# A change to a kernel

A Trainium2 kernel in raw Bass. Each change is traced through the code before it is run; then its result is given, and at the end why.

## The inputs

From the reference program:

~~~python
kernel_name = 'mk_adaln_d1_jaxref_r2_1c199f'
~~~

The reference program's inputs, by name, type and shape:

~~~text
L0_attn_x: float32 [1, 8192, 512]
L0_attn_Wq: float32 [1024, 512]
L0_attn_Wk: float32 [1024, 512]
L0_attn_Wv: float32 [1024, 512]
L0_attn_Wo: float32 [512, 1024]
L0_attn_Wg: float32 [1024, 512]
L0_attn_Wog: float32 [1024, 512]
L0_attn_Wd: float32 [16, 512]
L0_attn_bd: float32 [16]
L0_attn_norm_w: float32 [1024]
L0_ffn_W_r: float32 [512, 512]
L0_ffn_W_k: float32 [512, 512]
L0_ffn_W_v: float32 [512, 512]
L0_ffn_mu_r: float32 [512]
L0_ffn_mu_k: float32 [512]
L0_c: float32 [1, 512]
L0_wmod: float32 [512, 3072]
~~~

## The kernel

This version passes the check below. Parts that the changes do not touch are left out, as marked.

~~~python
from contextlib import ExitStack
import concourse.bass as bass
from concourse import mybir
F32 = mybir.dt.float32
F32R = mybir.dt.float32r
ALU = mybir.AluOpType
ACT = mybir.ActivationFunctionType
P = 128
DM = 512
HID = 1024
H = 16
DH = HID // H
TOK = 8192
CH = 128
NC = 2
T = NC * CH
NT = TOK // T
KD = DM // P
NP = HID // P
# ... lines 20 to 22 left out
def hold(eng, sem, value):
    if isinstance(value, int) and value <= 0:
        return
    eng.wait_ge(sem, value)
def signals(nc, ctx, prefix, names):
    return {n: ctx.enter_context(nc.semaphore(f"{prefix}_{n}")) for n in names.split()}
def three_passes(nc, out, w_hi, w_lo, x_hi, x_lo, first, last):
    nc.tensor.matmul(out, w_hi, x_hi, start=first, stop=False)
    nc.tensor.matmul(out, w_hi, x_lo, start=False, stop=False)
    return nc.tensor.matmul(out, w_lo, x_hi, start=False, stop=last)
def norm_parts(nc, ctx, name, sets):
    n = {"s": signals(nc, ctx, name, "x stats mv var_eps rstd xn")}
    for part, shape in (("x", [P, NC, DM]), ("stats", [P, sets, NC, 6]), ("mv", [P, sets, NC, 2]),
                        ("var_eps", [P, sets, NC]), ("rstd", [P, sets, NC])):
        n[part] = ctx.enter_context(nc.sbuf_tensor(f"{name}_norm_{part}", shape, F32))
    return n
def prepare(nc, t, jobs, name, norm=None, x_first=None, first=None):
    NS, NB = 4, 4
    is_mod = [len(job) == 2 for job in jobs]
    before = lambda flags, n: sum(flags[:n])
    banks_before = lambda n: 4 * (n - before(is_mod, n))
    with ExitStack() as ctx:
        stage = [ctx.enter_context(nc.sbuf_tensor(f"{name}_stage{n}", [P, 4, 512], F32)) for n in range(NS)]
        sums = ctx.enter_context(nc.sbuf_tensor(f"{name}_sums", [P, 2, 512], F32))
        bank = [ctx.enter_context(nc.psum_tensor(f"{name}_ps{n}", [P, 512], F32)) for n in range(NB)]
# ... lines 48 to 50 left out
        loaded = [ctx.enter_context(nc.semaphore(f"{name}_loaded{n}")) for n in range(NS)]
# ... lines 52 to 58 left out
        block = ctx.enter_context(nc.Block())
# ... lines 60 to 143 left out
        def _(dve):
# ... lines 145 to 163 left out
            for n, job in enumerate(jobs):
# ... lines 165 to 182 left out
                if is_mod[n]:
                    m = before(is_mod, n)
                    dve.wait_ge(loaded[n % NS], 16 * (n // NS + 1))
                    for k in range(KD):
                        rows, weight = stage[n % NS][:, k, :], t["silu_c"][:, k:k + 1]
# ... lines 188 to 190 left out
                            nc.vector.tensor_scalar(sums[:, m % 2, :], rows, weight, None, ALU.mult).then_inc(s["sum"], 1)
# ... lines 192 to 202 left out
                for k, (hi, lo, col_scale) in enumerate(job[2]):
                    m = banks_before(n) + k
                    dve.wait_ge(s["hi"], m + 1)
                    if col_scale is None:
                        nc.vector.tensor_tensor(lo, bank[m % NB][:, :], hi.bitcast(F32),
                                                ALU.subtract).then_inc(s["lo"], 1)
                    else:
                        nc.vector.scalar_tensor_tensor(out=lo, in0=bank[m % NB][:, :], scalar=col_scale,
                                                       in1=hi.bitcast(F32), op0=ALU.mult,
                                                       op1=ALU.subtract).then_inc(s["lo"], 1)
                if n == 1 and first:
# ... lines 214 to 217 left out
                    nc.vector.tensor_tensor(t["wd_lo"][:, :, :], wd_t, t["wd_hi"][:, :, :].bitcast(F32), ALU.subtract)
                    vecs = wd_ps[:, KD * H:KD * H + NV]
                    nc.vector.tensor_copy(t["mu"][:, :, :],
                                          vecs[:, 0:2 * KD].rearrange("p (m k) -> p m k", m=2)).then_inc(s["mu"], 1)
# ... lines 222 to 279 stand in the diff
USES += [(kind, b) for b in range(5, NP) for kind in KINDS] + [("v", 4), ("v", 5)]
BY_ACT = [u for u in USES if u[0] != "k"]
NU, NA = len(USES), len(BY_ACT)
# ... lines 283 to 289 stand in the diff
        def ps(name, shape):
            return ctx.enter_context(nc.psum_tensor(name, shape, F32))
        x = norm["x"]
        hT, h_hi, h_lo = h_parts
# ... lines 294 to 316 left out
        m_rows = sb("m_rows", [P, KD, 512])
# ... lines 318 to 324 left out
        psO = [psP[:, :, e, :] for e in range(2)]
        psH = [psP[:, :, 2 + e, :] for e in range(2)]
        psM = psP[:, 1, 2, 0:KD]
        psJ = [ps(f"psJ{n}", [P, 512]) for n in range(2)]
        psT = ps("psT", [P, 2, T])
        psX = ps("psX", [P, 2, NC, P])
        psN = psT[0:2 * NC * H, 0, 0:CH]
        psC = psT[:, 1, NC * H:5 * NC * H]
        s = signals(nc, ctx, "a", "xT hT h_hi h_lo h_kept zb softin e1 l soft g_raw cum w_new n_turned n_out n_rows "
                 "m_sum m_read m_out gate cur proj by_act k e mask score prob kT kw inc mid state held qg gla o_part o zero")
        s.update(norm["s"])
# ... lines 336 to 346 stand in the diff
                i, u = i - 1, u + NU
                if isinstance(i, int) and i < 0:
                    return
            kind, b = USES[u]
            if kind == "k":
                hold(eng, s["k"], NP * i + b + 1)
# ... lines 353 to 366 left out
        def grow_rows(sp, i, p):
            hold(sp, s["qg"], NP * i + p - 1)
            sp.dma_start(grown[:, p % 2, :],
                         cum_b[i, 1, 2 * p:2 * p + 2, :].unsqueeze(1).to_broadcast([2, DH, T])
                         ).then_inc(grow[p % 2], 16)
        m_buffer = [m_rows, cum_rows[:, :, :, :].rearrange("p a b t -> p a (b t)")]
        m_loaded = [ctx.enter_context(nc.semaphore(f"m_loaded{n}")) for n in range(2)]
        def load_mod(sp, m):
            hold(sp, s["m_sum"], KD * (m - 1))
# ... lines 376 to 390 stand in the diff
                        sp.dma_start(h_v[i, :, part, :, :], h[:, :, :].bitcast(F32)).then_inc(s["h_kept"], 16)
                if not gla and d == 1:
                    for m in range(2, len(MODS)):
                        load_mod(sp, m)
                if prep > 1 and d == (1 if gla else 2):
                    sp.wait_ge(s["xT"], KD * (i + 2))
                    sp.dma_start(x[:, :, :], x_v[i + 2]).then_inc(s["x"], 16)
# ... lines 398 to 400 left out
                if gla and d < 2:
                    for p in (2 * d, 2 * d + 1):
                        spread_rows(sp, j, p + 4)
                if gla and d > 0:
                    store_o(sp, j, 2 * d - 2)
                    store_o(sp, j, 2 * d - 1)
# ... lines 407 to 417 stand in the diff
                sp.wait_ge(s["n_out"], i + 1)
                for b in range(2):
                    sp.dma_start(cum_v[i, :, b, :, :], cum_out[:, b * DH:(b + 1) * DH]).then_inc(s["n_rows"], 16)
# ... lines 421 to 426 left out
        @block.sync
        def _(sp):
            sp.wait_ge(s["xT"], KD)
            sp.dma_start(x[:, :, :], x_v[1]).then_inc(s["x"], 16)
            load_mod(sp, 0)
# ... lines 432 to 439 stand in the diff
            store_o(sp, NT - 1, NP - 2)
            store_o(sp, NT - 1, NP - 1)
            for n in range(2):
                sp.wait_ge(store[n], 16 * NP // 2 * NT)
            sp.wait_ge(s["h_kept"], 32 * NT)
        def project(i, kind, b, pe, turns_decay=False, ready=None, turned=None):
            u = USES.index((kind, b))
            bank = psJ[u % 2]
            evacuated(pe, i, u - 2)
            for k in range(KD):
# ... lines 450 to 455 left out
                if kind == "v":
                    c, at, n = (b // 2, b % 2 * VZ, VZ) if b < 4 else (b - 4, 0, 512)
# ... lines 458 to 463 left out
                if k == 0 and turns_decay:
                    nc.tensor.transpose(psN, w_new[:, 0:2, :].rearrange("p a b -> p (a b)"),
                                        t["ident"][:, :]).then_inc(s["n_turned"], 1)
# ... lines 467 to 473 left out
                    last = nc.tensor.transpose(psX[:, e, c, :], kg[:, 2 * d + e, c * CH:(c + 1) * CH], t["ident"][:, :])
            last.then_inc(s["kT"], 1)
        def turn_x(pe, n, half):
# ... lines 477 to 482 left out
            for k in range(2):
                for c in range(NC):
                    at = (2 * half + k) * P
                    last = nc.tensor.transpose(psT[:, k, c * CH:(c + 1) * CH], x[:, c, at:at + P], t["ident"][:, :])
# ... lines 487 to 520 left out
        def add_kv(pe, d):
            for e in range(2):
                p = 2 * d + e
                for c in range(NC):
                    for b in range(2):
                        for h in range(2):
                            r, rows = slice(h * DH, (h + 1) * DH), slice(b * DH, (b + 1) * DH)
# ... lines 528 to 531 left out
        def scores(pe, d):
            for e in range(2):
                p = 2 * d + e
                for c in range(NC):
                    for b in range(2):
                        for h in range(2):
                            r, rows = slice(h * DH, (h + 1) * DH), slice(b * DH, (b + 1) * DH)
                            at = slice(c * CH + b * DH, c * CH + (b + 1) * DH)
                            last = nc.tensor.matmul(psS[e][rows, h, c * DH:(c + 1) * DH], kg[r, p, at], q[r, p, at],
                                                    start=True, stop=True, tile_position=(h * DH, b * DH))
            last.then_inc(s["score"], 1)
        def finish_mod(pe, m):
            pe.wait_ge(s["m_sum"], KD * (m + 1))
            hold(pe, s["m_out"], m)
            for b in range(KD):
# ... lines 547 to 553 stand in the diff
                behind = (j, d + 1) if gla and d + 1 < ND else (i, 0) if proj and d + 1 == ND else None
                follows = d > 0 or not opens
# ... lines 556 to 559 left out
                if gla and d == 0:
                    project(j, "v", 4, pe)
                    project(j, "v", 5, pe)
                if not gla and 2 * d in MOD_STEPS:
                    finish_mod(pe, MOD_STEPS.index(2 * d))
                if prep and (d == 0 if gla else d in (1, 2)):
                    turn_x(pe, i + 1, 0 if gla else d - 1)
# ... lines 567 to 572 stand in the diff
                    last = nc.tensor.matmul(psC[:, 2 * NC * H:4 * NC * H], t["ones"][:, :],
                                            g_half[:, :, :].rearrange("p b n -> p (b n)"), start=True, stop=True)
                    last.then_inc(s["cum"], 1)
                if proj and (d > 0 or not gla):
                    project(i, "g", 2 * d, pe, ready=ready if gla else None)
                elif gla:
# ... lines 579 to 584 stand in the diff
                        add_held(pe)
                    add_kv(pe, d)
                    scores(pe, d)
                if proj and gla and d == 0:
# ... lines 589 to 599 stand in the diff
                        pe.wait_ge(s["w_new"], i + 1)
# ... lines 601 to 604 left out
                    if not gla and 2 * d + 1 in MOD_STEPS:
# ... lines 606 to 608 left out
                    project(i, "k", 2 * d + 1, pe, turned=behind)
        @block.tensor
        def _(pe):
            turn_x(pe, 0, 0)
            turn_x(pe, 0, 1)
# ... lines 614 to 624 stand in the diff
        def affine_h(act, n, half):
# ... lines 626 to 628 left out
            for k in (2 * half, 2 * half + 1):
                nc.scalar.activation(hT[:, k, :], psT[:, k % 2, :], ACT.Identity, bias=t["mod"][:, SA, k:k + 1],
                                     scale=t["ca1"][:, k:k + 1]).then_inc(s["hT"], 1)
        def round_h(act, i):
            act.wait_ge(s["hT"], KD * (i + 1))
            hold(act, s["proj"], NU * i)
            hold(act, s["h_kept"], 32 * i)
            for k in range(KD):
                nc.scalar.copy(h_hi[:, k, :], hT[:, k, :]).then_inc(s["h_hi"], 1)
        def copy_v(act, i, b):
            bank = psJ[USES.index(("v", b)) % 2]
# ... lines 640 to 649 left out
        def copy_g(act, i, b):
            act.wait_ge(s["proj"], proj_done(i, ("g", b)))
            hold(act, s["k"], NP * i + b - 1)
            nc.scalar.activation(gate[:, b % 2, :], psJ[USES.index(("g", b)) % 2][:, 0:T], ACT.Tanh,
                                 scale=0.5).then_inc(s["by_act"], 1)
# ... lines 655 to 659 left out
        def copy_q(act, i, b):
# ... lines 661 to 663 left out
            nc.scalar.copy(q[:, b, :], psJ[USES.index(("q", b)) % 2][:, 0:T]).then_inc(s["by_act"], 1)
# ... lines 665 to 670 left out
        def keep_state(act, j, d):
            m = ND * j + d
            hold(act, s["gla"], m)
            for e in range(2):
                p = 2 * d + e
                hold(act, s["state"], NP * (j - 1) + p + 1)
                nc.scalar.copy(held[:, e, :], state[:, p, :]).then_inc(s["held"], 1)
        def copy_o(act, j, d):
# ... lines 679 to 686 stand in the diff
            hold(act, s["gla"], n // 2 if isinstance(n, int) else ND * j + p // 2)
            if p == 0:
                act.wait_ge(s["cur"], j + 1)
            for c in range(NC):
                for h in range(2):
# ... lines 692 to 706 stand in the diff
                    keep_state(act, j, d)
                    if d == 0:
                        copy_v(act, j, 5)
                    if d > 0 or not opens:
                        copy_o(act, j if d else j - 1, (d - 1) % ND)
                    if proj and d == 0:
                        copy_g(act, i, 0)
                    decays(act, j, 2 * d)
                if proj:
# ... lines 716 to 726 stand in the diff
                            copy_v(act, i, b)
                    copy_g(act, i, 2 * d + 1)
                    if d == 2:
                        softplus(act, i)
                    copy_q(act, i, 2 * d + 1)
                if prep and d in ((0, 1) if gla else (1, 2)):
                    affine_h(act, i + 1, d if gla else d - 1)
        @block.scalar
        def _(act):
            affine_h(act, 0, 0)
            affine_h(act, 0, 1)
# ... lines 738 to 749 stand in the diff
            for c in range(NC):
# ... lines 751 to 758 left out
            nc.vector.tensor_scalar(var_eps[:, :], mv[:, :, 1], LN_EPS, None, ALU.add).then_inc(s["var_eps"], 1)
        def norm_x(dve, n):
            dve.wait_ge(s["rstd"], n + 1)
            for c in range(NC):
                nc.vector.tensor_scalar(x[:, c, :], x[:, c, :], mv[:, c, 0:1], rstd[:, c:c + 1], ALU.subtract,
                                        ALU.mult).then_inc(s["xn"], 1)
        def rest_h(dve, i, k):
            dve.wait_ge(s["h_hi"], KD * i + k + 1)
            nc.vector.tensor_tensor(h_lo[:, k, :], hT[:, k, :], h_hi[:, k, :].bitcast(F32),
                                    ALU.subtract).then_inc(s["h_lo"], 1)
        def gate_k(dve, i, b):
            dve.wait_ge(s["by_act"], act_done(i, ("g", b)))
# ... lines 771 to 795 left out
        def weigh_mod(dve, m):
            dve.wait_ge(m_loaded[m % 2], 16 * (m // 2 + 1))
            hold(dve, s["m_read"], m)
            for k in range(KD):
                rows, weight = m_buffer[m % 2][:, k, :], t["silu_c"][:, k:k + 1]
                if k == 0:
                    nc.vector.tensor_scalar(m_sums[:, :], rows, weight, None, ALU.mult).then_inc(s["m_sum"], 1)
                else:
                    dve.wait_ge(s["m_sum"], KD * m + k)
                    nc.vector.scalar_tensor_tensor(out=m_sums[:, :], in0=rows, scalar=weight, in1=m_sums[:, :],
                                                   op0=ALU.mult, op1=ALU.add).then_inc(s["m_sum"], 1)
        def keep_mod(dve, m):
# ... lines 808 to 813 left out
            if v in (GA, GB):
# ... lines 815 to 819 left out
                nc.vector.tensor_scalar(sign[:, 3, :], sign[:, 0, :], -1.0, None, ALU.add).then_inc(s["gate"], 1)
                dve.wait_ge(s["gate"], 3 * m + 2)
                nc.vector.tensor_tensor(t["ga" if v == GA else "gb"][:, :], sign[:, 2, :], sign[:, 3, :],
                                        ALU.mult).then_inc(s["gate"], 1)
                dve.wait_ge(s["gate"], 3 * m + 3)
# ... lines 825 to 833 stand in the diff
                p = 2 * d + e
                n = NP * j + p
                dve.wait_ge(s["held"], n + 1)
                for m in range(4):
# ... lines 838 to 841 left out
                    nc.vector.scalar_tensor_tensor(out=into, in0=mid[:, e, m - 1, :] if m else state[:, p, :],
                                                   scalar=w_all[:, c, b, p:p + 1], in1=psK[e][:, b, c, :], op0=ALU.mult,
                                                   op1=ALU.add).then_inc(done, 1)
        def weigh_scores(dve, j, d):
            for e in range(2):
                dve.wait_ge(s["e"], NP * j + 2 * d + e + 1)
                pr = prob[:, e, :, :].rearrange("p (h c) t -> p h (c t)", h=2)
                nc.vector.tensor_tensor(pr, pr, psS[e], ALU.mult).then_inc(s["prob"], 1)
        def add_bias(dve, i):
            dve.wait_ge(s["by_act"], act_done(i, ("v", 3)))
            nc.vector.tensor_tensor(zt[:, 1, :, :], zt[:, 0, :, :],
                                    t["bd"][:, :].unsqueeze(1).to_broadcast([P, NC, H]),
                                    ALU.add).then_inc(s["zb"], 1)
            dve.wait_ge(s["zb"], i + 1)
            nc.vector.scalar_tensor_tensor(out=zt[:, 2, :, :], in0=zt[:, 1, :, :], scalar=-1.0,
                                           in1=zt[:, 1, :, :], op0=ALU.mult, op1=ALU.min).then_inc(s["softin"], 1)
        def log_decay(dve, i):
# ... lines 859 to 862 left out
            for b in range(2):
                rows = slice(b * DH, (b + 1) * DH)
# ... lines 865 to 881 left out
        def dve_first(dve, i):
# ... lines 883 to 886 left out
            for b in range(NP):
# ... lines 888 to 898 left out
                if b == 6:
# ... lines 900 to 906 stand in the diff
                    for k in range(KD):
                        rest_h(dve, i, k)
                if proj and d > 0:
# ... lines 910 to 915 stand in the diff
                    gate_k(dve, i, 2 * d)
                if proj and d == 3:
                    keep_rows(dve, i)
                if d > 0:
                    sum_o(dve, j, d - 1)
                weigh_scores(dve, j, d)
                if prep > 1 and d == 2:
                    norm_stats(dve, i + 2)
                if prep > 1 and d == 3:
                    norm_x(dve, i + 2)
                if proj and d == 2:
                    add_bias(dve, i)
# ... lines 928 to 936 stand in the diff
                gate_k(dve, i, NP - 1)
        @block.vector
        def _(dve):
# ... lines 940 to 942 left out
            for b in range(2):
                rows = slice(b * DH, (b + 1) * DH)
                nc.vector.tensor_scalar(later[rows, :], t["upto"][rows, rows], -1.0, -1.0e30, ALU.add, ALU.mult)
            nc.vector.memset(state[:, :, :], 0.0).then_inc(s["zero"], 1)
# ... lines 947 to 958 stand in the diff
            nc.gpsimd.tensor_tensor(rstd[:, :], var_eps[:, :], t["minus_half"][:, 0:NC], ALU.pow).then_inc(s["rstd"], 1)
        def mask_rows(pool, i, p):
            pool.wait_ge(spread[p % 4], 32 * (NP // 4 * i + p // 4 + 1))
            hold(pool, s["mask"], NP * i + p)
            nc.gpsimd.tensor_tensor(tick[:, 1:2], t["zeros"][:, :], t["zeros"][:, :], ALU.mult)
# ... lines 964 to 976 stand in the diff
                    rsqrt(pool, i + 2)
        @block.gpsimd
        def _(pool):
# ... lines 980 to 991 stand in the diff
        def ps(name, shape):
            return ctx.enter_context(nc.psum_tensor(name, shape, F32))
        h_hi, h_lo = h_next
        sb("o_filler", [P, 80])
        o = sb("o_cols", [P, NP, T])
        og = sb("og", [P, 2, 2, T])
# ... lines 998 to 1019 left out
        psT = ps("psT2", [P, KD, T])
# ... lines 1021 to 1032 left out
        block = ctx.enter_context(nc.Block())
# ... lines 1034 to 1041 left out
        def sp_tile(sp, i, att, ffn, prep):
            j = i - 1
            if att:
                hold(sp, s["keep"], i)
                sp.dma_start(x1[:, :, :], x_v[i]).then_inc(s["xb"], 16)
            if prep:
                sp.wait_ge(s["og"], 4 * (i + 1))
                load_h(sp, i + 1)
            if prep:
                sp.wait_ge(s["zl"], 4 * (i + 1))
                load_o(sp, i + 1)
            if ffn:
                for c in range(NC):
                    sp.wait_ge(s["fin"], NC * j + c + 1)
                    sp.dma_start(out_v[j, :, c, :], r[:, c, :]).then_inc(s["store"], 16)
# ... lines 1057 to 1066 left out
        def turn(pe, src, sem):
            for k in range(KD):
                for c in range(NC):
                    last = nc.tensor.transpose(psT[:, k, c * CH:(c + 1) * CH], src[:, c, k * P:(k + 1) * P],
                                               t["ident"][:, :])
                last.then_inc(sem, 1)
        def rows_product(bank, a_hi, a_lo, w, c, half, blocks, ready=()):
# ... lines 1074 to 1085 left out
        def pe_end(pe, j):
            pe.wait_ge(s["xr"], j + 1)
            pe.wait_ge(s["relu"], KD * j)
            for c in range(NC):
                rows_product(psW[c], *rows_end, W["r"], c, 0, KD).then_inc(s["rr"], 1)
# ... lines 1091 to 1099 left out
            for c in range(NC):
                ready = [(k, pe, s["ka"], KD * j + k + 1) for k in range(KD)]
                rows_product(psR[c], *acts_end, W["v2"], c, 0, KD, ready if c == 0 else ()).then_inc(s["kv"], 1)
        def pe_tile(pe, i, att, ffn, prep, behind=False):
# ... lines 1104 to 1109 stand in the diff
                    if n < 2:
                        hold(pe, s["relu"], KD * (i - 1))
                    else:
                        pe.wait_ge(s["sg"], 4 * i + n - 1)
                    for b in range(2 * n, 2 * n + 2):
                        for k in range(KD):
                            wh, wl = (a[:, k, b * P:(b + 1) * P] for a in W["og"])
                            last = three_passes(nc, psG[n % 2][:, b % 2 * T:(b % 2 + 1) * T], wh, wl, h_hi[:, k, :],
                                                h_lo[:, k, :], k == 0, k == KD - 1)
                    last.then_inc(s["og"], 1)
            if ffn and behind:
                turn_x2(pe, j)
            if att:
                pe.wait_ge(s["sum1"], i + 1)
                hold(pe, s["fin1"], NC * j)
                for c in range(NC):
                    last = nc.tensor.matmul(psR[0][:, c:c + 1], sq[:, 0, c * CH:(c + 1) * CH], t["ones"][:, 0:1],
# ... lines 1127 to 1136 stand in the diff
                hold(pe, s["fin1"], NC * j)
                for c in range(NC):
                    rows_product(psR[c], ra_hi, ra_lo, W["r"], c, 0, KD).then_inc(s["rr"], 1)
            if att and not prep:
                turn_x2(pe, i)
            if ffn:
                pe.wait_ge(s["xk"], j + 1)
                pe.wait_ge(s["x1"], NC * (i + 1) if att else NC * i)
# ... lines 1145 to 1152 left out
                for c in range(NC):
                    ready = [(k, pe, s["ka"], KD * j + k + 1) for k in range(KD)]
                    rows_product(psR[c], ra_hi, ra_lo, W["v2"], c, 0, KD, ready if c == 0 else ()).then_inc(s["kv"], 1)
        @block.tensor
        def _(pe):
# ... lines 1158 to 1163 left out
        def act_tile(act, i, att, ffn, prep):
# ... lines 1165 to 1317 left out
                nc.vector.tensor_copy(h2[:, :, 0:1], h2[:, :, T:T + 1]).then_inc(s["last"], 1)
# ... lines 1319 to 1357 left out
        def pool_tile(pool, i, att, ffn, prep):
            if att:
                pool.wait_ge(s["sq"], 2 * (i + 1))
                nc.gpsimd.tensor_tensor(sq[:, 0:4, :], sq[:, 0:4, :], sq[:, 4:8, :], ALU.add).then_inc(s["sum4"], 1)
                pool.wait_ge(s["sum4"], i + 1)
                nc.gpsimd.tensor_tensor(sq[:, 0:2, :], sq[:, 0:2, :], sq[:, 2:4, :], ALU.add).then_inc(s["sum2"], 1)
                pool.wait_ge(s["sum2"], i + 1)
                nc.gpsimd.tensor_tensor(sq[:, 0, :], sq[:, 0, :], sq[:, 1, :], ALU.add).then_inc(s["sum1"], 1)
                rsqrt(pool, 1, i, s["ve3"], s["rstd3"])
                rsqrt(pool, 0, i, s["ve2"], s["rstd2"])
# ... lines 1368 to 1374 left out
def adaln_gla_block(nc, x, wq, wk, wv, wo, wg, wog, wd, bd, norm_w, w_r, w_k, w_v, mu_r, mu_k, c, wmod, out):
    o_dram = nc.dram_tensor("o_dram", (NT, P, NP, T), F32).ap()
    x_v = x.rearrange("a (i c p) d -> (a i) p c d", c=NC, p=CH)
    out_v = out.rearrange("a (i c p) d -> (a i) p c d", c=NC, p=CH)
    cum_dram = nc.dram_tensor("cum_dram", (NT, 2 * H, T), F32).ap()
    cum_v = cum_dram.rearrange("i (a c) (b d t) -> i a b c d t", c=1, b=2, d=NC)
    cum_b = cum_dram.rearrange("i (a h) t -> i a h t", a=2)
    h_dram = nc.dram_tensor("h_dram", (NT, P, 2, KD * T), F32).ap()
    h_v = h_dram.rearrange("i p a (k t) -> i p a k t", k=KD)
    o_v = o_dram.rearrange("i p b (c t) -> i p b c t", c=NC)
    with ExitStack() as ctx:
        t = {}
        for name, shape, dt in (
            ("ones", [P, P], F32), ("ident", [P, P], F32), ("upto", [P, P], F32), ("after", [P, P], F32),
            ("zeros", [P, 1], F32), ("minus_half", [P, 4], F32), ("bd", [P, H], F32),
            ("mu", [P, 2, KD], F32), ("one_minus_mu", [P, 2, KD], F32), ("norm_w", [P, NP], F32),
            ("silu_c", [P, KD], F32), ("mod", [P, 6, KD], F32), ("ca1", [P, KD], F32), ("cb1", [P, KD], F32),
            ("ga", [P, KD], F32), ("gb", [P, KD], F32),
# ... lines 1393 to 1396 left out
        wmod_v = wmod.rearrange("(p t) (v n) -> v p t n", t=KD, v=6)
        def pair(ctx2, name, blocks, width):
            return [ctx2.enter_context(nc.sbuf_tensor(f"w_{name}_{part}", [P, blocks, width], F32R))
                    for part in ("hi", "lo")]
        def rows(w, n):
            return w.rearrange("(n r p) d -> n p r d", r=4, p=P)[n]
        with ExitStack() as first:
            W = {name: pair(first, name, KD, HID) for name in "qgk"}
            W["v0"] = pair(first, "v0", KD, 512 + H)
            norm = norm_parts(nc, first, "an", 1)
            first.enter_context(nc.sbuf_tensor("a_filler", [P, 8], F32))
            W["v1"] = pair(first, "v1", KD, 512)
            t["wd_hi"], t["wd_lo"] = (a[:, :, 512:512 + H] for a in W["v0"])
            h_parts = [first.enter_context(nc.sbuf_tensor(name, [P, KD, T], dt))
                       for name, dt in (("hT", F32), ("h_hi", F32R), ("h_lo", F32R))]
            jobs = []
            for name, w in (("q", wq), ("g", wg), ("k", wk), ("v", wv)):
                for n in range(2):
                    half = t["half"][:, 0:1] if name == "k" else None
                    into, at = (W[f"v{n}"], 0) if name == "v" else (W[name], n * 512)
                    cols = [(*(a[:, k, at:at + 512] for a in into), half) for k in range(KD)]
                    jobs.append((rows(w, n), None, cols))
                if name == "g":
                    jobs += [(wmod_v[v], v) for v in (SA, CA)]
            prepare(nc, t, jobs, "p", norm, x_v[0], small)
        with ExitStack() as second:
# ... lines 1423 to 1446 stand in the diff
def kernel(**inputs):
    import numpy as _np
# ... lines 1449 to 1453 left out
    for name in _INS:
        a = _np.ascontiguousarray(inputs[name])
        arrays[f"in_{name}_dram"] = a
        args.append(nc.dram_tensor(f"in_{name}_dram", a.shape, _mybir.dt.from_np(a.dtype), kind="ExternalInput").ap())
# ... lines 1458 to 1461 left out
~~~

## The check

Each version is built for the chip and then run in the instruction-level simulator with its race detector on. The run must end, and the outputs must be finite and agree with the reference within bounds. A version can fail by a data race, a semaphore race, a deadlock, NaN or inf, wrong values, a read of memory that it has not written, or a refusal by the build. The simulator fills memory that was never written with NaN and refuses most reads of bytes that still belong to an earlier tile. The race detector takes semaphore waits and drains, with what follows from them, as order. Queue order serves between TensorE's matmuls and transposes, except in the row-tile case below; on another engine it does not order a compute instruction's write after an earlier compute instruction's read, whatever the distance. It also counts as data races, when nothing orders them, two engines on one PSUM bank and 32-partition quadrant, reads included; two matmuls from different row tiles of one tiling mode into one bank and quadrant; and two Pool instructions in which different Q7 cores both read or both write the same 16 partitions, the cores being counted from each operand's start partition. A wait on an engine's compute instruction covers its earlier compute instructions. Most reads of SBUF or PSUM bytes last written under another tensor's name are refused, padding included.

## Change 1, to the kernel above

~~~diff
--- before.py
+++ after.py
@@ -222,58 +222,6 @@
                     nc.vector.tensor_copy(t["norm_w"][:, :], vecs[:, 2 * KD:])
                     dve.wait_ge(s["mu"], 1)
                     nc.vector.tensor_scalar(t["one_minus_mu"][:, :, :], t["mu"][:, :, :], -1.0, 1.0, ALU.mult, ALU.add)
-def weight_steps(nc, t, jobs, s, loaded, stage, scaled, bank):
-    NS, NB = len(stage), len(bank)
-    scales = [job[1] is not None for job in jobs]
-    scaled_before = lambda n: sum(scales[:n])
-    def load(eng, n):
-        if n >= NS and scales[n - NS]:
-            eng.wait_ge(s["scaled"], scaled_before(n - NS + 1))
-        elif n >= NS:
-            eng.wait_ge(s["read"], n - NS + 1)
-        eng.dma_start(stage[n % NS][:, :, :], jobs[n][0]).then_inc(loaded[n % NS], 16)
-    def scale(pool, n):
-        earlier = [m for m in range(n) if scales[m]]
-        pool.wait_ge(loaded[n % NS], 16 * (n // NS + 1))
-        if earlier:
-            pool.wait_ge(s["read"], earlier[-1] + 1)
-        for r in range(4):
-            last = nc.gpsimd.tensor_scalar(scaled[:, r, :], stage[n % NS][:, r, :], jobs[n][1][:, r:r + 1],
-                                           1.0, ALU.mult, ALU.mult)
-        last.then_inc(s["scaled"], 1)
-    def turn(pe, n):
-        if scales[n]:
-            pe.wait_ge(s["scaled"], scaled_before(n + 1))
-        else:
-            pe.wait_ge(loaded[n % NS], 16 * (n // NS + 1))
-        src = scaled if scales[n] else stage[n % NS]
-        for k in range(4):
-            hold(pe, s["lo"], 4 * n + k - NB + 1)
-            for r in range(4):
-                last = nc.tensor.transpose(bank[(4 * n + k) % NB][:, r * P:(r + 1) * P], src[:, r, k * P:(k + 1) * P],
-                                           t["ident"][:, :])
-            last.then_inc(s["turned" if k < 3 else "read"], 1)
-    def round_hi(act, n):
-        for k, (hi, _, col_scale) in enumerate(jobs[n][2]):
-            src = bank[(4 * n + k) % NB]
-            if k < 3:
-                act.wait_ge(s["turned"], 3 * n + k + 1)
-            else:
-                act.wait_ge(s["read"], n + 1)
-            if col_scale is None:
-                nc.scalar.copy(hi, src[:, :]).then_inc(s["hi"], 1)
-            else:
-                nc.scalar.activation(hi, src[:, :], ACT.Copy, scale=col_scale).then_inc(s["hi"], 1)
-    def rest_lo(dve, n):
-        for k, (hi, lo, col_scale) in enumerate(jobs[n][2]):
-            src = bank[(4 * n + k) % NB]
-            dve.wait_ge(s["hi"], 4 * n + k + 1)
-            if col_scale is None:
-                nc.vector.tensor_tensor(lo, src[:, :], hi.bitcast(F32), ALU.subtract).then_inc(s["lo"], 1)
-            else:
-                nc.vector.scalar_tensor_tensor(out=lo, in0=src[:, :], scalar=col_scale, in1=hi.bitcast(F32),
-                                               op0=ALU.mult, op1=ALU.subtract).then_inc(s["lo"], 1)
-    return load, scale, turn, round_hi, rest_lo
 KINDS = "gqk"
 VZ = (512 + H) // 2
 USES = [(kind, b) for b in range(5) for kind in KINDS] + [("v", b) for b in range(4)]
@@ -283,7 +231,7 @@
 ND = NP // 2
 MODS = (GA, GB, SB, CB)
 MOD_STEPS = (1, 2, 4, 6)
-def attention_pass(nc, t, W, norm, h_parts, next_jobs, stage, h_next, h_loaded, wmod_v, x_v, o_v, h_v, cum_v, cum_b):
+def attention_pass(nc, t, W, norm, h_parts, chunks, w_loads, h_next, h_loaded, wmod_v, x_v, o_v, h_v, cum_v, cum_b):
     with ExitStack() as ctx:
         def sb(name, shape, dt=F32):
             return ctx.enter_context(nc.sbuf_tensor(name, shape, dt))
@@ -336,11 +284,12 @@
         store = [ctx.enter_context(nc.semaphore(f"a_store{n}")) for n in range(2)]
         spread = [ctx.enter_context(nc.semaphore(f"a_spread{n}")) for n in range(4)]
         grow = [ctx.enter_context(nc.semaphore(f"a_grow{n}")) for n in range(2)]
-        w_bank = [psJ[0], psJ[1], psT[:, :, :].rearrange("p k t -> p (k t)")]
-        load_w, scale_w, turn_w, round_w, rest_w = weight_steps(
-            nc, t, next_jobs, signals(nc, ctx, "w", "turned hi lo scaled read"),
-            [ctx.enter_context(nc.semaphore(f"w_loaded{n}")) for n in range(len(stage))], stage, m_rows, w_bank)
-        NW = len(next_jobs)
+        w_bank = psT[:, :, :].rearrange("p k t -> p (k t)")
+        w_raw = m_rows[:, 0, :].rearrange("p (r d) -> p r d", r=4)
+        w_hi, w_lo = (m_rows[:, n, :] for n in (2, 3))
+        o_buffer = [o, m_rows[:, 1, :].rearrange("p (e h t) -> p e h t", e=2, h=NC)]
+        s.update({f"w_{n}": sem for n, sem in signals(nc, ctx, "w", "raw scaled turned hi lo kept").items()})
+        scaled_before = lambda n: sum(chunk[1] is not None for chunk in chunks[:n])
         block = ctx.enter_context(nc.Block())
         def evacuated(eng, i, u):
             if u < 0:
@@ -376,15 +325,22 @@
             sp.dma_start(m_buffer[m % 2][:, :, :], wmod_v[MODS[m]]).then_inc(m_loaded[m % 2], 16)
         def store_o(sp, j, p):
             sp.wait_ge(s["o"], NP * j + p + 1)
-            sp.dma_start(o_v[j, :, p, :, :], o[:, p % 2, :, :]).then_inc(store[p % 2], 16)
-        def sp_tile(sp, i, gla, proj, prep, opens=False):
+            sp.dma_start(o_v[j, :, p, :, :], o_buffer[p // 2 % 2][:, p % 2, :, :]).then_inc(store[p % 2], 16)
+        def load_chunk(sp, n):
+            hold(sp, s["w_turned"], n)
+            sp.dma_start(w_raw, chunks[n][0]).then_inc(s["w_raw"], 16)
+        def keep_chunk(sp, n):
+            sp.wait_ge(s["w_lo"], n + 1)
+            for part, rows in enumerate((w_hi, w_lo)):
+                sp.dma_start(chunks[n][2][part], rows).then_inc(s["w_kept"], 16)
+        def sp_tile(sp, i, gla, proj, prep, opens=False, chunk=None):
             j = i - 1
             for d in range(ND):
                 if not proj and d == 0:
                     sp.wait_ge(s["proj"], NU * NT)
                     sp.wait_ge(s["h_kept"], 32 * NT)
-                    load_w(sp, 0)
-                    load_w(sp, 1)
+                    for part, h in enumerate(h_next):
+                        sp.dma_start(h[:, :, :].bitcast(F32), h_v[0, :, part, :, :]).then_inc(h_loaded, 16)
                 if proj and d == 0:
                     sp.wait_ge(s["h_lo"], KD * (i + 1))
                     for part, h in enumerate((h_hi, h_lo)):
@@ -407,11 +363,10 @@
                 elif gla and not opens:
                     store_o(sp, j - 1, NP - 2)
                     store_o(sp, j - 1, NP - 1)
-                if not proj and d == 0:
-                    load_w(sp, 2)
-                if not proj and d == 3:
-                    for part, h in enumerate(h_next):
-                        sp.dma_start(h[:, :, :].bitcast(F32), h_v[0, :, part, :, :]).then_inc(h_loaded, 16)
+                if chunk is not None and d == 0:
+                    load_chunk(sp, chunk)
+                if chunk is not None and d == 2:
+                    keep_chunk(sp, chunk)
             if not gla:
                 sp.wait_ge(s["m_sum"], KD * len(MODS))
             if proj:
@@ -432,8 +387,8 @@
             load_mod(sp, 1)
             sp_tile(sp, 0, False, True, 2)
             sp_tile(sp, 1, True, True, 2, True)
-            with sp.Fori(2, NT - 2) as i:
-                sp_tile(sp, i, True, True, 2)
+            for i in range(2, NT - 2):
+                sp_tile(sp, i, True, True, 2, False, i - 2)
             sp_tile(sp, NT - 2, True, True, 1)
             sp_tile(sp, NT - 1, True, True, 0)
             sp_tile(sp, NT, True, False, 0)
@@ -547,7 +502,15 @@
                 last = nc.tensor.matmul(psM[:, b:b + 1], m_sums[:, b * P:(b + 1) * P], t["ones"][:, 0:1],
                                         start=True, stop=True)
             last.then_inc(s["m_read"], 1)
-        def pe_tile(pe, i, gla, proj, prep, opens=False):
+        def turn_chunk(pe, i, n):
+            if chunks[n][1] is not None:
+                pe.wait_ge(s["w_scaled"], scaled_before(n + 1))
+            pe.wait_ge(s["w_raw"], 16 * (n + 1))
+            pe.wait_ge(s["hT"], KD * (i + 2))
+            for r in range(4):
+                last = nc.tensor.transpose(w_bank[:, r * P:(r + 1) * P], w_raw[:, r, :], t["ident"][:, :])
+            last.then_inc(s["w_turned"], 1)
+        def pe_tile(pe, i, gla, proj, prep, opens=False, chunk=None):
             j = i - 1
             for d in range(ND):
                 m = ND * j + d
@@ -567,6 +530,8 @@
                 if proj and d == 3:
                     pe.wait_ge(s["g_raw"], i + 1)
                     pe.wait_ge(s["hT"], KD * (i + 2 if prep else i + 1))
+                    if chunk is not None:
+                        pe.wait_ge(s["w_lo"], chunk + 1)
                     for n3, side in enumerate(("upto", "after")):
                         nc.tensor.matmul(psC[:, n3 * NC * H:(n3 + 1) * NC * H], t[side][:, :], g_raw[:, :],
                                          start=True, stop=True)
@@ -579,6 +544,8 @@
                     ready()
                 if prep and gla and d == 1:
                     turn_x(pe, i + 1, 1)
+                if chunk is not None and d == 2:
+                    turn_chunk(pe, i, chunk)
                 if gla:
                     if follows:
                         weigh_v(pe, (d - 1) % ND)
@@ -589,11 +556,6 @@
                     project(i, "g", 0, pe)
                 if behind and not proj:
                     turn_k(pe, *behind)
-                if not proj and d == 1:
-                    pe.wait_ge(s["by_act"], NA * NT)
-                if not proj and d > 0:
-                    turn_w(pe, 2 * d - 2)
-                    turn_w(pe, 2 * d - 1)
                 if proj:
                     project(i, "q", 2 * d, pe)
                     if d == 3:
@@ -614,11 +576,10 @@
             pe_tile(pe, 0, False, True, 2)
             pe_tile(pe, 1, True, True, 2, True)
             for i in range(2, NT - 2):
-                pe_tile(pe, i, True, True, 2)
+                pe_tile(pe, i, True, True, 2, False, i - 2)
             pe_tile(pe, NT - 2, True, True, 1)
             pe_tile(pe, NT - 1, True, True, 0)
             pe_tile(pe, NT, True, False, 0)
-            turn_w(pe, NW - 1)
             o_ready(pe, ND * NT - 1)
             weigh_v(pe, ND - 1)
             add_held(pe)
@@ -679,8 +640,19 @@
             m = ND * j + d
             act.wait_ge(s["gla"], m + 1)
             for e in range(2):
-                hold(act, store[e], 16 * m)
-                nc.scalar.copy(o[:, e, :, :], psH[e]).then_inc(s["o_part"], 1)
+                hold(act, store[e], 16 * (m - 1))
+                nc.scalar.copy(o_buffer[d % 2][:, e, :, :], psH[e]).then_inc(s["o_part"], 1)
+        def round_chunk(act, n):
+            act.wait_ge(s["w_turned"], n + 1)
+            hold(act, s["w_kept"], 32 * n)
+            if chunks[n][3] is None:
+                nc.scalar.copy(w_hi.bitcast(F32R), w_bank).then_inc(s["w_hi"], 1)
+            else:
+                nc.scalar.activation(w_hi.bitcast(F32R), w_bank, ACT.Copy, scale=chunks[n][3]).then_inc(s["w_hi"], 1)
+        def load_weight(act, n):
+            dst, src, loaded = w_loads[n]
+            for part in range(2):
+                act.dma_start(dst[part][:, :, :].bitcast(F32), src[part]).then_inc(loaded, 16)
         def decays(act, j, p):
             n, e = NP * j + p, p % 2
             act.wait_ge(s["mask"], n + 1)
@@ -692,15 +664,22 @@
                     last = nc.scalar.activation(prob[:, e, 2 * h + c, :], rows_of(p)[:, h, c * DH:(c + 1) * DH], ACT.Exp,
                                                 bias=w_cur[:, 0, c, 2 * p + h:2 * p + h + 1], scale=-1.0)
             last.then_inc(s["e"], 1)
-        def act_tile(act, i, gla, proj, prep, opens=False):
+        def act_tile(act, i, gla, proj, prep, opens=False, chunk=None):
             j = i - 1
             for d in range(ND):
+                if not proj and d == 0:
+                    act.wait_ge(s["proj"], NU * NT)
+                    act.wait_ge(s["h_kept"], 32 * NT)
+                    act.wait_ge(s["w_kept"], 32 * len(chunks))
+                    load_weight(act, 0)
                 if proj and d == 0:
                     round_h(act, i)
                 if proj and d == 3:
                     turn_decay(act, i)
                 if proj and (d > 0 or not gla):
                     copy_g(act, i, 2 * d)
+                if chunk is not None and d == 2:
+                    round_chunk(act, chunk)
                 if gla:
                     if d == 0:
                         copy_v(act, j, 4)
@@ -716,11 +695,8 @@
                     copy_q(act, i, 2 * d)
                 if gla:
                     decays(act, j, 2 * d + 1)
-                if not proj and d > 0:
-                    for n in (2 * d - 2, 2 * d - 1):
-                        round_w(act, n)
-                        if n + len(stage) < NW:
-                            load_w(act, n + len(stage))
+                if not proj:
+                    load_weight(act, d + 1)
                 if proj:
                     if d == 2:
                         for b in range(4):
@@ -738,12 +714,11 @@
             act.wait_ge(s["zero"], 1)
             act_tile(act, 0, False, True, 2)
             act_tile(act, 1, True, True, 2, True)
-            with act.Fori(2, NT - 2) as i:
-                act_tile(act, i, True, True, 2)
+            for i in range(2, NT - 2):
+                act_tile(act, i, True, True, 2, False, i - 2)
             act_tile(act, NT - 2, True, True, 1)
             act_tile(act, NT - 1, True, True, 0)
             act_tile(act, NT, True, False, 0)
-            round_w(act, NW - 1)
             copy_o(act, NT - 1, ND - 1)
         def norm_stats(dve, n):
             dve.wait_ge(s["x"], 16 * (n + 1))
@@ -825,9 +800,16 @@
         def sum_o(dve, j, d):
             dve.wait_ge(s["o_part"], NP * j + 2 * d + 2)
             for e in range(2):
-                nc.vector.tensor_tensor(o[:, e, :, :].rearrange("p h (b t) -> p h b t", b=2),
-                                        o[:, e, :, :].rearrange("p h (b t) -> p h b t", b=2),
-                                        psO[e].rearrange("p b (h t) -> p h b t", h=2), ALU.add).then_inc(s["o"], 1)
+                both = o_buffer[d % 2][:, e, :, :].rearrange("p h (b t) -> p h b t", b=2)
+                nc.vector.tensor_tensor(both, both, psO[e].rearrange("p b (h t) -> p h b t", h=2),
+                                        ALU.add).then_inc(s["o"], 1)
+        def rest_chunk(dve, n):
+            dve.wait_ge(s["w_hi"], n + 1)
+            if chunks[n][3] is None:
+                nc.vector.tensor_tensor(w_lo.bitcast(F32R), w_bank, w_hi, ALU.subtract).then_inc(s["w_lo"], 1)
+            else:
+                nc.vector.scalar_tensor_tensor(out=w_lo.bitcast(F32R), in0=w_bank, scalar=chunks[n][3], in1=w_hi,
+                                               op0=ALU.mult, op1=ALU.subtract).then_inc(s["w_lo"], 1)
         def grow_state(dve, j, d):
             dve.wait_ge(s["score"], ND * j + d + 1)
             for e in range(2):
@@ -900,7 +882,7 @@
                     keep_rows(dve, i)
             next_decay(dve, i)
             weigh_k(dve, i, 0)
-        def dve_tile(dve, i, proj, prep, opens=False):
+        def dve_tile(dve, i, proj, prep, opens=False, chunk=None):
             j = i - 1
             for d in range(ND):
                 if proj and d == 0:
@@ -910,6 +892,8 @@
                     gate_k(dve, i, 2 * d - 1)
                 grow_q(dve, j, d)
                 grow_state(dve, j, d)
+                if chunk is not None and d == 2:
+                    rest_chunk(dve, chunk)
                 if d == 0 and not opens:
                     sum_o(dve, j - 1, ND - 1)
                 if proj:
@@ -928,9 +912,6 @@
                     log_decay(dve, i)
                 if d + 1 < ND:
                     weigh_k(dve, j, d + 1)
-                if not proj and d > 0:
-                    rest_w(dve, 2 * d - 2)
-                    rest_w(dve, 2 * d - 1)
             if proj:
                 next_decay(dve, i)
                 weigh_k(dve, i, 0)
@@ -947,12 +928,11 @@
             dve.wait_ge(s["zero"], 1)
             dve_first(dve, 0)
             dve_tile(dve, 1, True, 2, True)
-            with dve.Fori(2, NT - 2) as i:
-                dve_tile(dve, i, True, 2)
+            for i in range(2, NT - 2):
+                dve_tile(dve, i, True, 2, False, i - 2)
             dve_tile(dve, NT - 2, True, 1)
             dve_tile(dve, NT - 1, True, 0)
             dve_tile(dve, NT, False, 0)
-            rest_w(dve, NW - 1)
             sum_o(dve, NT - 1, ND - 1)
         def rsqrt(pool, n):
             pool.wait_ge(s["var_eps"], n + 1)
@@ -964,13 +944,19 @@
             rows = rows_of(p).rearrange("p h (c t) -> p h c t", c=NC)
             nc.gpsimd.tensor_tensor(rows, rows, later[:, :].unsqueeze(1).unsqueeze(1).to_broadcast([P, 2, NC, DH]),
                                     ALU.add).then_inc(s["mask"], 1)
-        def pool_tile(pool, i, gla, proj, prep):
+        def scale_chunk(pool, n):
+            pool.wait_ge(s["w_raw"], 16 * (n + 1))
+            for r in range(4):
+                last = nc.gpsimd.tensor_scalar(w_raw[:, r, :], w_raw[:, r, :], chunks[n][1][:, r:r + 1],
+                                               1.0, ALU.mult, ALU.mult)
+            last.then_inc(s["w_scaled"], 1)
+        def pool_tile(pool, i, gla, proj, prep, chunk=None):
             j = i - 1
             for p in range(NP):
                 if gla:
                     mask_rows(pool, j, p)
-                if not proj and 1 <= p <= NW and next_jobs[p - 1][1] is not None:
-                    scale_w(pool, p - 1)
+                if chunk is not None and p == 1 and chunks[chunk][1] is not None:
+                    scale_chunk(pool, chunk)
                 if p == 0 and not gla:
                     rsqrt(pool, i + 1)
                 if p == 5 and prep > 1:
@@ -980,12 +966,12 @@
             pool.wait_ge(s["zero"], 1)
             pool_tile(pool, 0, False, True, 2)
             pool_tile(pool, 1, True, True, 2)
-            with pool.Fori(2, NT - 2) as i:
-                pool_tile(pool, i, True, True, 2)
+            for i in range(2, NT - 2):
+                pool_tile(pool, i, True, True, 2, i - 2)
             pool_tile(pool, NT - 2, True, True, 1)
             pool_tile(pool, NT - 1, True, True, 0)
             pool_tile(pool, NT, True, False, 0)
-def output_pass(nc, t, W, h_next, h_loaded, x_v, o_v, h_v, out_v):
+def output_pass(nc, t, W, w_loaded, h_next, h_loaded, x_v, o_v, h_v, out_v):
     with ExitStack() as ctx:
         def sb(name, shape, dt=F32):
             return ctx.enter_context(nc.sbuf_tensor(name, shape, dt))
@@ -1104,6 +1090,8 @@
             j = i - 1
             if ffn and not behind:
                 turn_x2(pe, j)
+            if att and not ffn:
+                pe.wait_ge(w_loaded["og"], 32)
             if att:
                 pe.wait_ge(s["hl"], 32 * (i + 1))
                 for n in range(4):
@@ -1127,10 +1115,15 @@
                                             start=True, stop=True)
                 last.then_inc(s["ss"], 1)
                 hold(pe, s["relu"], KD * j)
+                if not ffn:
+                    pe.wait_ge(w_loaded["o"], 32)
                 for c in range(NC):
                     ready = [(2 * n, pe, s["zl"], 4 * i + n + 1) for n in range(4)]
                     rows_product(psW[c], z_hi, z_lo, W["o"], c, 0, NP, ready if c == 0 else ()).then_inc(s["wo"], 1)
             if ffn:
+                if behind:
+                    for name in ("r", "k2", "v2"):
+                        pe.wait_ge(w_loaded[name], 32)
                 pe.wait_ge(s["xr"], j + 1)
                 if att:
                     pe.wait_ge(s["ve3"], i + 1)
@@ -1423,24 +1416,27 @@
             W2 = {"og": pair(second, "og", KD, HID), "o": pair(second, "o", NP, DM)}
             for name in ("r", "k2", "v2"):
                 W2[name] = pair(second, name, KD, DM)
-            cols = {name: [(*(a[:, k, :] for a in W2[name]), None) for k in range(KD)] for name in ("r", "k2", "v2")}
-            og, o = [], []
+            w_dram = {name: nc.dram_tensor(f"w_{name}_dram", (2, *W2[name][0].shape), F32).ap() for name in W2}
+            def parts(name, block, at):
+                return [w_dram[name][part][:, block, at:at + 512] for part in range(2)]
+            def columns(src, k):
+                return src[:, :, k * P:(k + 1) * P]
+            chunks = [(columns(rows(wog, n), k), None, parts("og", k, n * 512), None) for n in range(2) for k in range(KD)]
             for n in range(2):
-                og.append((rows(wog, n), None, [(*(a[:, k, n * 512:(n + 1) * 512] for a in W2["og"]), None)
-                                                for k in range(KD)]))
-                o.append((wo.rearrange("(r p) (n d) -> n p r d", p=P, n=2)[n], t["ga"],
-                          [(*(a[:, 4 * n + k, :] for a in W2["o"]), t["norm_w"][:, 4 * n + k:4 * n + k + 1])
-                           for k in range(4)]))
-            jobs = [og[0], o[0], og[1], o[1], (rows(w_r, 0), None, cols["r"]), (rows(w_v, 0), t["gb"], cols["v2"]),
-                    (rows(w_k, 0), None, cols["k2"])]
+                halves = wo.rearrange("(r p) (n d) -> n p r d", p=P, n=2)[n]
+                chunks += [(columns(halves, k), t["ga"], parts("o", 4 * n + k, 0), t["norm_w"][:, 4 * n + k:4 * n + k + 1])
+                           for k in range(KD)]
+            for name, w, scale in (("r", w_r, None), ("k2", w_k, None), ("v2", w_v, t["gb"])):
+                chunks += [(columns(rows(w, 0), k), scale, parts(name, k, 0), None) for k in range(KD)]
+            w_loaded = {name: second.enter_context(nc.semaphore(f"w_{name}_loaded")) for name in W2}
+            w_loads = [(W2[name], w_dram[name], w_loaded[name]) for name in ("og", "o", "r", "k2", "v2")]
             second.enter_context(nc.sbuf_tensor("h_filler", [P, 48], F32))
             h_next = [second.enter_context(nc.sbuf_tensor(name, [P, KD, T], F32R)) for name in ("h_hi2", "h_lo2")]
             h_loaded = second.enter_context(nc.semaphore("h_loaded"))
             with ExitStack() as between:
-                stage = [between.enter_context(nc.sbuf_tensor(f"w_stage{n}", [P, 4, 512], F32)) for n in range(3)]
-                between.enter_context(nc.sbuf_tensor("w_filler", [P, 128], F32))
-                attention_pass(nc, t, W, norm, h_parts, jobs, stage, h_next, h_loaded, wmod_v, x_v, o_v, h_v, cum_v, cum_b)
-            output_pass(nc, t, W2, h_next, h_loaded, x_v, o_v, h_v, out_v)
+                between.enter_context(nc.sbuf_tensor("w_gap", [P, 3 * 4 * 512 + 128], F32))
+                attention_pass(nc, t, W, norm, h_parts, chunks, w_loads, h_next, h_loaded, wmod_v, x_v, o_v, h_v, cum_v, cum_b)
+            output_pass(nc, t, W2, w_loaded, h_next, h_loaded, x_v, o_v, h_v, out_v)
 _INS = ["L0_attn_x", "L0_attn_Wq", "L0_attn_Wk", "L0_attn_Wv", "L0_attn_Wo", "L0_attn_Wg", "L0_attn_Wog", "L0_attn_Wd",
         "L0_attn_bd", "L0_attn_norm_w", "L0_ffn_W_r", "L0_ffn_W_k", "L0_ffn_W_v", "L0_ffn_mu_r", "L0_ffn_mu_k", "L0_c",
         "L0_wmod"]
~~~

### Trace

1. Hunks in order.
- `weight_steps` is removed (semaphores scaled, read, turned, hi, lo; banks `psJ[0]`, `psJ[1]`, `psT`; three stages).
- The `attention_pass` signature takes `chunks` and `w_loads`.
- Setup: `w_bank` is all of `psT`; `w_raw` is `m_rows[:, 0]`; `w_hi`, `w_lo` are `m_rows[:, 2]` and `[:, 3]`; `o_buffer` is `o` and `m_rows[:, 1]`; new semaphores w_raw, w_scaled, w_turned, w_hi, w_lo, w_kept.
- SP: `store_o` takes its buffer by `p // 2 % 2`; `load_chunk` at d=0, `keep_chunk` at d=2; `h_next` loads move to d=0 of the last tile; the loop is unrolled.
- PE: `turn_chunk` at d=2, a wait on w_lo at d=3.
- ACT: `copy_o` holds `store[e]` at `16 * (m - 1)`; `round_chunk`; `load_weight` by DMA.
- DVE: `sum_o` by buffer, `rest_chunk`. Pool: `scale_chunk` at p=1.
- `output_pass` gains waits on `w_loaded`; the top level builds 28 chunks and `w_dram`.

2. Chunk counts. og gives 2*4 = 8, o gives 2*4 = 8, and r, k2, v2 give 12, so 28. NT = 8192/256 = 32, and the loops run i = 2..29 with chunk i-2 = 0..27. The first trip is chunk 0, the last is chunk 27. `act.wait_ge(s["w_kept"], 32 * len(chunks))` asks for 896, and `keep_chunk` adds two DMAs of 16 in each of 28 trips, which is 896. The counts agree.

3. Who last used `m_rows` before chunk 0? `load_mod` writes it for m = 0 and 2, and `weigh_mod` on DVE reads it. SP ends tile 0 with `sp.wait_ge(s["m_sum"], KD * len(MODS))`, which is 16, so the load of `w_raw` in tile 2 follows every read. Later reloads wait `hold(sp, s["w_turned"], n)`, the count after the transposes of chunk n-1. Only one w_raw DMA is in flight at a time, because w_turned n itself follows `pe.wait_ge(s["w_raw"], 16 * n)`.

4. In-place scaling. Chunk 8 is the first scaled one. Pool waits w_raw 144, writes `w_raw`, and increments w_scaled; PE waits `scaled_before(9)` = 1. `tensor_scalar` on Pool has only SBUF operands. `t["ga"]` comes from tile 0 or 1, far earlier. This closes.

5. `psT` sharing. Does `turn_chunk` overwrite data of `turn_x`? It waits `s["hT"]` at KD*(i+2), which counts all four `affine_h` increments for tile i+1, so ACT has finished reading the bank. ACT reads it after w_turned, DVE after w_hi, so no two engines share the bank at once. At d=3 PE waits `s["w_lo"]` at chunk+1 before it writes `psC`, which lies in the same bank. Both rereaders are then done, since w_lo follows w_hi.

6. Can these waits form a cycle? PE d=2 needs ACT's `affine_h` at the end of d=1, which needs `turn_x(i + 1, 1)` at PE d=1. ACT `round_chunk` comes after `copy_g(i, 4)`, whose product PE issues before `turn_chunk`. DVE reaches `rest_chunk` after `grow_state(j, 2)`, which needs `scores(2)` and held; PE issues `scores` after `turn_chunk`, and ACT reaches `keep_state` after `round_chunk`. SP reaches `keep_chunk` after the d=2 stores, fed by `sum_o(j, 1)` at DVE d=2. No printed cycle appears.

7. `w_hi` and `w_lo` reuse. `round_chunk(n)` holds `w_kept` at 32n. `keep_chunk(n)` is issued only after w_lo n+1, hence after that hold, so only the two DMAs of chunk n-1 can be outstanding and the full total is awaited. `rest_chunk` comes after w_hi, so `w_lo` is covered too. This count is exact.

8. The output buffers. Let m = ND*j + d. `copy_o` writes `o_buffer[d % 2]`, last used by m-2. Its line is `hold(act, store[e], 16 * (m - 1))`. `store_o` does `.then_inc(store[p % 2], 16)` with p = 2d+e, so p % 2 = e for every d: the stores of both buffers add to the same `store[e]`. The old threshold 16*m demanded all earlier stores, and so kept one DMA in flight per semaphore. Does the new one still permit only one?

9. By hand for e=0, tile 1, j=0. m=0: hold of -16 returns at once; ACT writes `o`, DVE adds, SP issues store 0 at d=1. m=1: hold of 0 returns at once; ACT writes `m_rows[:, 1]`, DVE adds at d=2, SP issues store 1 on `store[0]`. m=2 (ACT d=3): wait `store[0]` >= 16, meant to say store 0 has landed. Is store 0's completion ordered before the issue of store 1? SP waits for `o`, `qg`, `xT`, `h_lo` and the like between them; it waits for `store[n]` only at the very end. `sum_o(0, 1)` depends on `copy_o(0, 1)`, which waited for no store. Nothing printed orders it.

10. So both stores may be in flight on `store[0]`. The Trainium skill (DMA: Bandwidth & Descriptors) states that each participating engine posts its own +1, that two DMAs sharing one semaphore can let a wait pass early because the later one's increments fill the count, and that one semaphore per in-flight slot is needed. Here 8 from store 0 and 8 from store 1 meet 16 while part of `o` is still unread. On HWDGE, completion is not FIFO per issuing engine, so issue order on SP does not save it.

11. A middle trip: tile 10, j=9, d=2, m=38. The wait is for 16*37 = 592, the first 37 stores, the last being m=36. Store 37 is issued once `copy_o` 37 has passed its own wait for 16*36 = 576, which leaves store 36 open. The same overlap recurs at later m; the last is m=127. The wait can be met by different increments, and behind it lies an unordered overwrite of a buffer still being stored.

12. Remaining places. `load_weight` uses one semaphore per weight with two DMAs and a wait for 32, the full total. It starts after `s["proj"]` = NU*NT and `w_kept`, so the old projection weights are no longer read and `w_dram` is written. The first-tile guards, `if not ffn` and `if behind`, precede the products that use those weights. The call with `behind` set is in lines left out. `h_next` loads follow `h_kept` 32*NT. The bitcasts only relabel 4-byte dtypes, and `rest_chunk` has one PSUM input.

13. Weighing. Chunk staging, bank sharing, deadlock and weight loading close on printed lines. The shared `store[e]` with a threshold one store behind does not close, and it arises in tile 1, before any chunk is handled. The wait itself is ambiguous, so a semaphore race is the expected first report; the data race on `o` would be its consequence and ranks second. Wrong values would be less likely to be what is reported. The forecast is a failure by semaphore race at `copy_o`.

Verdict before the run: it fails with a semaphore race (chance of passing: 6 in 100).

### Result

The version failed with a semaphore race.

~~~text
SemaphoreRace: Activation (I-26466) waits for semaphore $170 a_store0 >= 16, which can be met by SP (I-528) (incremented it to 16) and also by SP (I-536) (incremented it to 32): on hardware the wait may pass after either.
~~~

## Trying a fix

Steps 8 to 11 found this fault: `a_store0 >= 16` is the hold of `copy_o` for m=2, and I-528 and I-536 are likely stores 0 and 1, which share `store[0]` across both buffers. A repair can use one semaphore per buffer and half, with thresholds and the final waits recounted.

~~~diff
--- before.py
+++ after.py
@@ -282,5 +282,5 @@
                  "m_sum m_read m_out gate cur proj by_act k e mask score prob kT kw inc mid state held qg gla o_part o zero")
         s.update(norm["s"])
-        store = [ctx.enter_context(nc.semaphore(f"a_store{n}")) for n in range(2)]
+        store = [ctx.enter_context(nc.semaphore(f"a_store{n}")) for n in range(4)]
         spread = [ctx.enter_context(nc.semaphore(f"a_spread{n}")) for n in range(4)]
         grow = [ctx.enter_context(nc.semaphore(f"a_grow{n}")) for n in range(2)]
@@ -326,5 +326,5 @@
         def store_o(sp, j, p):
             sp.wait_ge(s["o"], NP * j + p + 1)
-            sp.dma_start(o_v[j, :, p, :, :], o_buffer[p // 2 % 2][:, p % 2, :, :]).then_inc(store[p % 2], 16)
+            sp.dma_start(o_v[j, :, p, :, :], o_buffer[p // 2 % 2][:, p % 2, :, :]).then_inc(store[p % 4], 16)
         def load_chunk(sp, n):
             hold(sp, s["w_turned"], n)
@@ -395,6 +395,6 @@
             store_o(sp, NT - 1, NP - 2)
             store_o(sp, NT - 1, NP - 1)
-            for n in range(2):
-                sp.wait_ge(store[n], 16 * NP // 2 * NT)
+            for n in range(4):
+                sp.wait_ge(store[n], 16 * NP // 4 * NT)
             sp.wait_ge(s["h_kept"], 32 * NT)
         def project(i, kind, b, pe, turns_decay=False, ready=None, turned=None):
@@ -641,5 +641,5 @@
             act.wait_ge(s["gla"], m + 1)
             for e in range(2):
-                hold(act, store[e], 16 * (m - 1))
+                hold(act, store[d % 2 * 2 + e], 16 * (m // 2))
                 nc.scalar.copy(o_buffer[d % 2][:, e, :, :], psH[e]).then_inc(s["o_part"], 1)
         def round_chunk(act, n):
~~~

Because ND is even, buffer d % 2 has had m // 2 earlier stores, so the hold asks for the full total of its own semaphore. The next store there follows that hold, leaving one in flight. Each of four semaphores ends at 16 * 64 = 1024, which the final waits ask for. Two more semaphores should fit. The main risk is a second fault in the chunk path or the last tile's waits, which the early stop left untested. Chance of passing: 77 in 100.

The patched version passed the check.

The run confirms that the semaphore race on the stores is gone and that no second fault stood behind it in the simulator; the patched version was not run on a chip. The patch cures the fault: each slot of `o_buffer` has its own count, and `copy_o` waits only for the stores of that slot. It gives up neither the second buffer nor its overlap, and costs two more semaphores. The printed lines show no other place to mend.

## Why change 1 failed

The rule is one semaphore per in-flight slot, from the Trainium skill's page on DMA. Before the change, `copy_o` held `store[e]` at `16 * m`, which asked for every earlier store on that semaphore before `o` was written again. A later store could then not be issued until the earlier ones had landed. With `16 * (m - 1)`, the wait leaves one store uncounted, and at m=2 nothing orders its increments after the wait or after the increments that the wait counts. A chip can be harmed by the failing version: ACT could overwrite `o` while it is still being stored.

The trace in hindsight. Steps 8 to 10 decided it: step 8 saw that both buffers feed `store[e]`, step 9 that nothing orders store 0's completion before store 1's issue, and step 10 applied the rule of one semaphore per slot. The chunk counts and the waits of step 11 hold when recounted. Step 9 lists `xT` and `h_lo` among SP's waits between the two stores, but in tile 1 the printed ones come at d=1 and d=0, ahead of store 0; its conclusion stands. Step 12's claim about the `behind` call rests on left-out lines, as it says. The patched version passes with chunk staging, bank sharing and weight loading untouched, so those closings stand for the simulator. Step 13's secondary data race on `o` was not reported separately; the patch removes it with the same wait.

To carry over. When a buffer written out by DMA is doubled and the wait relaxed by one, check that each slot has its own completion semaphore, or that every DMA on a shared one which the wait does not count is ordered after the wait or after the increments that it counts. Otherwise the wait can be met by the wrong DMA.
